# A change to a kernel

A Trainium2 kernel in Tile. Each change is traced through the code before it is run; then its result is given, and at the end why.

## The inputs

From the reference program:

~~~python
kernel_name = 'mk_conv_seq_d2_conv_nchw64_685f7f'
~~~

The reference program's inputs, by name, type and shape:

~~~text
x: float32 [32, 64, 56, 56]
L0_conv_W2: float32 [8, 8, 36]
L0_conv_b2: float32 [64]
L0_conv_W3: float32 [8, 8, 120]
L0_conv_b3: float32 [64]
L0_conv_beta2: float32 [1, 64, 1, 1]
L0_conv_beta3: float32 [1, 64, 1, 1]
L1_conv_w_inside: float32 [64, 64, 1, 1]
L1_conv_gamma1: float32 [64]
L1_conv_beta1: float32 [64]
L1_conv_mean1: float32 [64]
L1_conv_var1: float32 [64]
L1_conv_w_dw: float32 [64, 1, 3, 3]
L1_conv_gamma2: float32 [64]
L1_conv_beta2: float32 [64]
L1_conv_mean2: float32 [64]
L1_conv_var2: float32 [64]
~~~

## The kernel

This version passes the check below.

~~~python
from contextlib import ExitStack
import numpy as np
import concourse.bass as bass
import concourse.tile as tile
from concourse import mybir
from concourse._compat import with_exitstack
FP = mybir.dt.float32
AF = mybir.ActivationFunctionType
ALU = mybir.AluOpType
AX = mybir.AxisListType
PSUM = bass.MemoryType.PSUM
G = 8
CPG = 8
C = G * CPG
CRED = C // 2
H = W = 56
N = H * W
CH = 7 * W
NCH = N // CH
HALF = NCH // 2
QT = 128
NQ = N // QT
TAIL = N - NQ * QT
BANK = 512
QB = 32
QW = N // 4
NBL = -(-QW // QB)
CG = C + 1
PER = BANK // CG
NK = 3
AUX = (NBL - NK * PER) * CG
NPC = -(-N // (BANK - AUX))
PCH = -(-N // NPC)
PCS = [(p, min(PCH, N - p)) for p in range(0, N, PCH)]
NROT = 6
EXT = CPG + NROT - 1
GM = 3
EPS = 1e-5
CONV3_SCALE = 0.1
STEPS = [
    (0, [0, 2, 4, 5]),
    (1, [0, 2, 4, 1]),
    (2, [0, 2, 4, 5]),
    (3, [0, 2, 4, 1]),
    (4, []),
]
NSLOT = 4
NRND = 5
NPROD = sum(1 + len(bs) for _, bs in STEPS)
PERM = np.array([(h * 4 + gl) * CPG + i for h in range(2) for i in range(CPG) for gl in range(4)])
COLS = ["b2", "beta2_0", "b3", "beta3_0", "gamma2", "beta2", "mean2", "var2"]
ROWS = ["beta2_0", "beta3_0", "gamma1", "beta1", "mean1", "var1"]
@with_exitstack
def tile_poly_conv_attention(
    ctx: ExitStack,
    tc: tile.TileContext,
    x: bass.AP,
    wpoly: bass.AP,
    wi: bass.AP,
    wd: bass.AP,
    cols: bass.AP,
    rows: bass.AP,
    out: bass.AP,
):
    nc = tc.nc
    B = out.shape[0]
    NP = B // 2
    IT = 2 * NQ + 1
    before = {}
    def pin(i):
        i = getattr(i, "ins", i)
        if i.engine in before:
            tc.add_manual_dep(
                i,
                before[i.engine],
                mybir.DependencyInfo(mybir.DependencyClass.NoSync, mybir.DependencyReason.DATA),
                reason="order",
            )
        before[i.engine] = i.name
    class Pinned:
        def __init__(self, eng):
            self.eng = eng
        def __getattr__(self, op):
            f = getattr(self.eng, op)
            def call(*args, **kw):
                i = f(*args, **kw)
                pin(i)
                return i
            return call
    pe, dve, act, pool, sync = map(Pinned, (nc.tensor, nc.vector, nc.scalar, nc.gpsimd, nc.sync))
    const = ctx.enter_context(tc.tile_pool(name="const", bufs=1))
    xp = ctx.enter_context(tc.tile_pool(name="xp", bufs=2))
    prp = ctx.enter_context(tc.tile_pool(name="prp", bufs=8))
    yp = ctx.enter_context(tc.tile_pool(name="yp", bufs=1))
    thp = ctx.enter_context(tc.tile_pool(name="thp", bufs=1))
    ep = ctx.enter_context(tc.tile_pool(name="ep", bufs=5))
    rp = ctx.enter_context(tc.tile_pool(name="rp", bufs=1))
    sp = ctx.enter_context(tc.tile_pool(name="sp", bufs=5))
    ps = ctx.enter_context(tc.tile_pool(name="ps", bufs=1, space=PSUM))
    pa = ctx.enter_context(tc.tile_pool(name="pa", bufs=1, space=PSUM))
    px = ctx.enter_context(tc.tile_pool(name="px", bufs=1, space=PSUM))
    wq = const.tile([128, NRND, 2, 32], FP, name="wq")
    w4 = const.tile([128, 128], FP, name="w4")
    at = 0
    for s, (_, bs) in enumerate(STEPS):
        for h in range(2) if s < NSLOT else ():
            act.dma_start(
                out=wq[s::NSLOT, :, h, :],
                in_=wpoly[h * 32 : h * 32 + 32, at : at + NRND, h * 32 : h * 32 + 32],
            )
        if s == NSLOT:
            act.dma_start(out=w4, in_=wpoly[:, at, :])
        at += 1 + len(bs)
    colt = const.tile([128, len(COLS)], FP, name="colt")
    wdt = const.tile([128, 9], FP, name="wdt")
    wit = const.tile([128, C], FP, name="wit")
    rowt = const.tile([128, len(ROWS), C], FP, name="rowt")
    act.dma_start(out=rowt, in_=rows.partition_broadcast(128))
    for half in (0, C):
        act.dma_start(out=colt[half : half + C, :], in_=cols)
        act.dma_start(out=wdt[half : half + C, :], in_=wd)
        act.dma_start(out=wit[half : half + C, :], in_=wi)
    ax = px.tile([128, BANK], FP, name="ax")
    dve.memset(ax, 0.0)
    tt = const.tile([128, N], FP, name="tt")
    gq = const.tile([128, 2, NQ, 2, CG], FP, name="gq")
    gx = const.tile([128, 2, CG], FP, name="gx")
    pool.memset(gq[:, :, :, :, C:].rearrange("p a q j c -> p (a q j) c"), 1.0)
    pool.memset(gx[:, :, C:], 1.0)
    def col(name):
        return colt[:, COLS.index(name) : COLS.index(name) + 1]
    def row(name):
        return rowt[:, ROWS.index(name), :]
    def rsqrt_eps(name, var, n):
        v = const.tile([128, n], FP, name=f"v_{name}")
        dve.tensor_scalar(v, var, EPS, None, ALU.add)
        s = const.tile([128, n], FP, name=f"s_{name}")
        act.activation(s, v, AF.Sqrt)
        r = const.tile([128, n], FP, name=f"r_{name}")
        dve.reciprocal(r, s)
        h = const.tile([128, n], FP, name=f"h_{name}")
        dve.tensor_tensor(h, r, r, ALU.mult)
        dve.tensor_tensor(h, h, v, ALU.mult)
        dve.tensor_scalar(h, h, -0.5, 1.5, ALU.mult, ALU.add)
        dve.tensor_tensor(r, r, h, ALU.mult)
        return r
    b3row = const.tile([128, C], FP, name="b3row")
    dve.tensor_scalar(b3row, row("beta3_0"), CONV3_SCALE, None, ALU.mult)
    for k in range(NRND):
        by = row("beta2_0") if k == 0 else b3row
        w = wq[:, k, :, :].rearrange("p h o -> p (h o)")
        dve.tensor_tensor(w, w, by, ALU.mult)
    for half in (0, C):
        w = w4[:, half : half + C]
        dve.tensor_tensor(w, w, row("beta2_0"), ALU.mult)
    bias0 = const.tile([128, 1], FP, name="bias0")
    dve.tensor_tensor(bias0, col("b3"), col("beta3_0"), ALU.mult)
    dve.tensor_scalar(bias0, bias0, CONV3_SCALE, None, ALU.mult)
    t0 = const.tile([128, 1], FP, name="t0")
    dve.tensor_tensor(t0, col("b2"), col("beta2_0"), ALU.mult)
    dve.tensor_tensor(bias0, bias0, t0, ALU.add)
    s1 = rsqrt_eps("bn1", row("var1"), C)
    dve.tensor_tensor(s1, s1, row("gamma1"), ALU.mult)
    dve.tensor_tensor(wit, wit, s1, ALU.mult)
    bias1 = const.tile([128, C], FP, name="bias1")
    dve.tensor_tensor(bias1, row("mean1"), s1, ALU.mult)
    dve.tensor_tensor(bias1, row("beta1"), bias1, ALU.subtract)
    bias1r = const.tile([128, GM, C], FP, name="bias1r")
    for k in range(GM):
        dve.tensor_copy(bias1r[:, k, :], bias1)
    s2 = rsqrt_eps("bn2", col("var2"), 1)
    dve.tensor_tensor(s2, s2, col("gamma2"), ALU.mult)
    dve.tensor_scalar(wdt, wdt, s2, W / H, ALU.mult, ALU.mult)
    bias2 = const.tile([128, 1], FP, name="bias2")
    dve.tensor_tensor(bias2, col("mean2"), s2, ALU.mult)
    dve.tensor_tensor(bias2, col("beta2"), bias2, ALU.subtract)
    yt = yp.tile([128, 2, N], FP, name="y")
    ys = [yt[:, p, :] for p in range(2)]
    prods = {}
    NB = 8
    BR = H // NB
    stored = set()
    LOADS = {
        "0": [(0, 1, 0, 0)],
        "a": [(0, 1, 0, 1)],
        "2": [(0, 1, 2, 0)],
        "4": [(0, 1, 4, 0)],
        "b": [(0, 2, 5, 0), (1, 2, 1, 0)],
    }
    ROOM = {"q": 8, "pr": 17, "xc": 2}
    taken = dict.fromkeys(ROOM, 0)
    def products(n, c, ks, eng):
        p0, w = PCS[c]
        ident = f"{n}_{c}_{ks[0]}"
        def load(name, k):
            t = xp.tile(
                [128, PCH], FP, name=f"x{name}_{ident}_{k}",
                tag="x0" if name == "0" else "xs", bufs=5 if name == "0" else 8,
            )
            for s0, every, d, grow in LOADS[name]:
                src = bass.AP(
                    x.tensor,
                    ((4 * n + k) * EXT + d) * 4 * N + p0,
                    [[N, 32], [grow * 4 * N, NSLOT // every], [1, w]],
                )
                sync.dma_start(out=t[s0::every, :w] if every > 1 else t[:, :w], in_=src)
            return t[:, :w]
        x0 = {}
        rounds = [{}]
        both = []
        prods[n, c, ks] = rounds, both
        yield "q", len(ks)
        for k in ks:
            x0[k] = load("0", k)
            xa = load("a", k)
            q = prp.tile([128, PCH], FP, name=f"q_{ident}_{k}", tag="q", bufs=ROOM["q"])[:, :w]
            eng.tensor_tensor(q, x0[k], xa, ALU.mult)
            rounds[0][k] = q
        for r, of in enumerate(("0", "2", "4", "b")):
            rounds.append({})
            yield "pr", len(ks)
            for k in ks:
                xr = x0[k] if of == "0" else load(of, k)
                p = prp.tile([128, PCH], FP, name=f"p_{ident}_{k}_{r}", tag="pr", bufs=ROOM["pr"])[:, :w]
                eng.tensor_tensor(p, rounds[0][k], xr, ALU.mult)
                rounds[-1][k] = p
        at = slice(ks[0] * 32, ks[-1] * 32 + 32)
        yield "xc", 1
        yield "pr", 1
        for d in (0, 4):
            t = xp.tile([128, PCH], FP, name=f"xc{d}_{ident}", tag=f"xc{d}", bufs=ROOM["xc"])
            for k in ks:
                src = bass.AP(x.tensor, ((4 * n + k) * EXT + d) * 4 * N + p0, [[N, 32], [1, w]])
                sync.dma_start(out=t[k * 32 : k * 32 + 32, :w], in_=src)
            both.append(t[at, :w])
        p4 = prp.tile([128, PCH], FP, name=f"p4_{ident}", tag="pr", bufs=ROOM["pr"])[at, :w]
        eng.tensor_tensor(p4, both[0], both[1], ALU.mult)
        rounds.append({k: p4 for k in ks})
    feeds = []
    def advance():
        while feeds:
            gen, need = feeds[0]
            if need is None:
                need = next(gen, False)
                if need is False:
                    feeds.pop(0)
                    continue
            feeds[0] = gen, need
            tag, m = need
            if taken[tag] + m > ROOM[tag]:
                return
            taken[tag] += m
            feeds[0] = gen, None
    def feed(n, c, ks, eng):
        feeds.append((products(n, c, ks, eng), None))
    def clear():
        dve.memset(ax[:, AUX:], 0.0)
    def poly(n, c, ks, rs):
        p0, w = PCS[c]
        rounds = prods[n, c, ks][0]
        at = slice(ks[0] * 32, ks[-1] * 32 + 32)
        for r in rs:
            for k in ks:
                pe.matmul(
                    out=ax[k * 32 : k * 32 + 32, AUX : AUX + w],
                    lhsT=wq[:, r, k % 2, :] if r < NRND else w4[at, k * 32 : k * 32 + 32],
                    rhs=rounds[r][k],
                    start=False,
                    stop=(r == NRND),
                    skip_group_check=True,
                )
            taken["pr" if r else "q"] -= 1 if r == NRND else len(ks)
    def poly_out(n, c, ks):
        p0, w = PCS[c]
        at = slice(ks[0] * 32, ks[-1] * 32 + 32)
        assert all((n - 2, b) in stored for b in range(NB) if n > 1 and b * BR * W < p0 + w)
        xc = prods.pop((n, c, ks))[1][0]
        taken["xc"] -= 1
        dve.scalar_tensor_tensor(
            ys[n % 2][at, p0 : p0 + w], ax[at, AUX : AUX + w], bias0[at], xc, ALU.add, ALU.add
        )
    ths = {}
    def load_theta(b):
        y = ys[b // 2 % 2]
        p0 = (b % 2) * C
        th = thp.tile([128, N], FP, name=f"th_{b}", tag=f"th{b % 2}")
        for r in range(4):
            sync.dma_start(out=th[r * 32 : r * 32 + 32, :], in_=y[p0 : p0 + CRED, :])
        ths[b] = th
    def g_in(n, qs, j):
        y = ys[n % 2]
        kr = slice(j * C, j * C + C)
        for i, q in enumerate(qs):
            pr = slice(0, 128) if q < NQ else kr
            pe.matmul(
                out=ax[pr, AUX + i * C : AUX + i * C + C],
                lhsT=y[kr, q * QT : min(N, q * QT + QT)],
                rhs=wit[kr, :],
                start=False,
                stop=True,
                skip_group_check=True,
            )
    def g_out(n, qs, j):
        if qs[0] < NQ:
            m = len(qs)
            dst = gq[:, n % 2, qs[0] : qs[0] + m, j, :C]
            src = ax[:, AUX : AUX + m * C].rearrange("p (q c) -> p q c", c=C)
            by = bias1r[:, :m, :]
        else:
            at = slice(j * C, j * C + C)
            dst, src, by = gx[at, n % 2, :C], ax[at, AUX : AUX + C], bias1[at, :]
        dve.tensor_tensor(dst, src, by, ALU.add)
        dve.tensor_scalar(dst, dst, 0.0, 6.0, ALU.max, ALU.min)
    def tile_at(t):
        n, r = divmod(t, IT)
        return n, (0 if r < NQ else 2 if r == NQ else 1), r % (NQ + 1)
    es = {}
    stats = {}
    avs = {}
    def scores(t, half):
        n, kind, q = tile_at(t)
        if half == 0:
            es[t] = ep.tile([128, N], FP, name=f"e_{t}", tag="e")
            mx = sp.tile([128, 2], FP, name=f"mx_{t}", tag="mx")
            nm = sp.tile([128, 1], FP, name=f"nm_{t}", tag="nm")
            z = sp.tile([128, 1], FP, name=f"z_{t}", tag="z")
            rz = sp.tile([128, 1], FP, name=f"rz_{t}", tag="rz")
            stats[t] = mx, nm, z, rz
        p = ps.tile([128, HALF, BANK], FP, name=f"ps_{t}_{half}", tag="ps")
        for j in range(HALF):
            r = j * 32
            c = half * HALF + j
            for i in (0, 1) if kind == 2 else (kind,):
                th = ths[2 * n + i][r : r + CRED, :]
                o0, k0, m = (i * C, NQ * QT, TAIL) if kind == 2 else (0, q * QT, QT)
                pe.matmul(
                    out=p[o0 : o0 + m, j, :CH],
                    lhsT=th[:, k0 : k0 + m],
                    rhs=th[:, bass.ts(c, CH)],
                    start=True,
                    stop=True,
                )
        e = es[t][:, half * HALF * CH : (half + 1) * HALF * CH]
        dve.tensor_scalar(
            e.rearrange("p (j c) -> p j c", c=CH), p[:, :, :CH], 1.0, None, ALU.mult, ALU.max,
            accum_out=stats[t][0][:, half : half + 1],
        )
    def first_softmax(t):
        mx, nm, z, _ = stats[t]
        dve.tensor_reduce(nm, mx, AX.X, ALU.max, negate=True)
        act.activation(es[t], es[t], AF.Exp, bias=nm, scale=1.0, accum_out=z)
    def second_softmax(t):
        _, _, z, rz = stats.pop(t)
        dve.reciprocal(rz, z)
        act.activation(es[t], es[t], AF.Exp, scale=rz)
    def block(av, i):
        if i < NK * PER:
            return av[:, i // PER, i % PER * CG : (i % PER + 1) * CG]
        return ax[:, (i - NK * PER) * CG : (i - NK * PER + 1) * CG]
    def attend(t, b, part):
        n, kind, q = tile_at(t)
        e = es[t]
        rows_ = slice((b % 2) * C, (b % 2) * C + C) if kind == 2 else slice(0, 128)
        g = gx[rows_, n % 2, :] if kind == 2 else gq[:, n % 2, q, kind, :]
        first = kind == b % 2 == 0 and q == 0 or kind == 2 and b % 2 == 1
        last = kind == 2 and b % 2 == 0 or kind == b % 2 == 1 and q == NQ - 1
        if first and part == 0:
            avs[b] = pa.tile([128, NK, BANK], FP, name=f"av_{b}", tag="av")
        for i in range(0, 2 * PER) if part == 0 else range(2 * PER, NBL):
            o = block(avs[b], i)
            for j in range(4):
                q0 = j * QW + min(i * QB, QW - QB)
                pe.matmul(
                    out=o[j * 32 : j * 32 + 32, :],
                    lhsT=e[rows_, q0 : q0 + QB],
                    rhs=g,
                    start=first and i < NK * PER and i % PER == 0,
                    stop=last,
                    skip_group_check=True,
                )
    nums = {}
    def take(b, k):
        if k == 0:
            nums[b] = rp.tile([128, 2, NBL, QB], FP, name=f"num_{b}", tag="num")
        i0, i1 = k * PER, min(NBL, (k + 1) * PER)
        src = avs[b][:, k, :] if k < NK else ax
        src = src[:, : (i1 - i0) * CG].rearrange("p (i c) -> p i c", c=CG)
        rd = sp.tile([128, PER, 1], FP, name=f"rd_{b}_{k}", tag="rd")[:, : i1 - i0, :]
        dve.reciprocal(rd, src[:, :, C:])
        dve.tensor_tensor(
            nums[b][:, :, i0:i1, :],
            src[:, :, :C].rearrange("p i (h c) -> p h i c", h=2),
            rd.unsqueeze(1).to_broadcast([128, 2, i1 - i0, QB]),
            ALU.mult,
        )
        if k == NK:
            dve.memset(ax[:, :AUX], 0.0)
            del avs[b]
    def turn(b, h):
        if h == 0:
            tr = rp.tile([128, 2, QW], FP, name=f"tr_{b}", tag="tr")
            nums[b] = nums[b], tr
        num, tr = nums[b]
        dve.transpose(
            tr[:, h, : QW - QW % QB], num[:, h, : NBL - 1, :].rearrange("p i c -> p (i c)")
        )
        dve.transpose(tr[:, h, QW - QB :], num[:, h, NBL - 1, :])
    def place(b):
        _, tr = nums.pop(b)
        for h in range(2):
            o0 = (b % 2) * C + h * 32
            for j in range(4):
                sync.dma_start(
                    out=tt[o0 : o0 + 32, bass.ts(j, QW)], in_=tr[j * 32 : j * 32 + 32, h, :]
                )
    TAPS = [(4, 1, 1)] + [(k, *divmod(k, 3)) for k in range(9) if k != 4]
    def conv_step(n, i):
        b, i = divmod(i, 9)
        k, dy, dx = TAPS[i]
        y = ys[n % 2]
        blk = y[:, bass.ts(b, BR * W)]
        if i == 0:
            dve.tensor_scalar(blk, blk, bias2, None, ALU.add)
        r0, r1 = max(b * BR, 1 - dy), min(b * BR + BR, H + 1 - dy)
        x0, x1 = max(0, 1 - dx), min(W, W + 1 - dx)
        yr = y.rearrange("p (r w) -> p r w", w=W)[:, r0:r1, x0:x1]
        tr = tt.rearrange("p (r w) -> p r w", w=W)
        dve.scalar_tensor_tensor(
            yr,
            tr[:, r0 + dy - 1 : r1 + dy - 1, x0 + dx - 1 : x1 + dx - 1],
            wdt[:, k : k + 1],
            yr,
            ALU.mult,
            ALU.add,
        )
        if i == 8:
            stored.add((n, b))
            sync.dma_start(
                out=out[2 * n : 2 * n + 2].rearrange("b c n -> (b c) n")[:, bass.ts(b, BR * W)],
                in_=blk,
            )
    beside = {}
    def put(t, at, what):
        beside.setdefault((t, at), []).append(what)
    def run(t, at):
        for f in beside.pop((t, at), []):
            f()
    LAG = 3
    ALL, ONE, TWO = (0, 1, 2, 3), (0, 1), (2, 3)
    last = NP * IT
    def unit(hs, todo, out_):
        def go():
            todo()
            if out_ is not None:
                out_()
                clear()
        put(hs // 2, f"aux{hs % 2}", go)
    def poly_unit(n, c, ks, slots):
        per = (NRND + 1) // len(slots)
        for i, hs in enumerate(slots):
            rs = range(i * per, i * per + per)
            unit(
                hs,
                lambda rs=rs: poly(n, c, ks, rs),
                (lambda: poly_out(n, c, ks)) if i == len(slots) - 1 else None,
            )
    def g_unit(n, qs, j, hs):
        unit(hs, lambda: g_in(n, qs, j), lambda: g_out(n, qs, j))
    GS = [list(range(q, min(q + GM, NQ))) for q in range(0, NQ, GM)] + [[NQ]]
    def ready(qs):
        end = min(N, (qs[-1] + 1) * QT)
        return next(c for c, (p, w) in enumerate(PCS) if p + w >= end)
    put(-1, "aux0", lambda: [feed(0, c, ONE, dve) for c in range(NPC)])
    for c in range(NPC):
        for r in range(NRND + 1):
            put(-1, "aux0", advance)
            put(-1, "aux0", lambda c=c, r=r: poly(0, c, ONE, [r]))
        put(-1, "aux0", advance)
        put(-1, "aux0", lambda c=c: poly_out(0, c, ONE))
        put(-1, "aux0", clear)
        if c == NPC - 1:
            put(-1, "aux0", lambda: load_theta(0))
        for qs in GS:
            if ready(qs) == c:
                g_unit(0, qs, 0, -2)
    put(0, "feed", lambda: [feed(0, c, TWO, pool) for c in range(NPC)])
    for c in range(NPC):
        poly_unit(0, c, TWO, [2 * c + 2, 2 * c + 3])
    put(NPC + 1, "loads", lambda: load_theta(1))
    for i, qs in enumerate(GS):
        g_unit(0, qs, 1, 2 * NPC + 2 + i)
    for n in range(NP):
        base = n * IT
        if n:
            put(base + 2, "loads", lambda n=n: load_theta(2 * n + 1))
        if n + 1 < NP:
            todo = []
            for c in range(NPC):
                todo += [(c, i) for i in range(3)]
                todo += [(qs, j) for qs in GS for j in range(2) if ready(qs) == c]
            hs0 = 2 * base + (2 * NPC + 2 + len(GS) if n == 0 else 20)
            hs1 = 2 * (base + IT) - 3
            at = [hs0 + i * (hs1 - hs0) // (len(todo) - 1) for i in range(len(todo))]
            slots = {}
            for what, hs in zip(todo, at):
                if isinstance(what[0], int):
                    slots.setdefault(what[0], []).append(hs)
            for what, hs in zip(todo, at):
                if isinstance(what[0], list):
                    g_unit(n + 1, *what, hs)
                elif what[1] == 0:
                    poly_unit(n + 1, what[0], ALL, slots[what[0]])
            put(slots[NPC - 1][-1] // 2 + 1, "loads", lambda n=n: load_theta(2 * n + 2))
            put(
                base + (NPC if n == 0 else 3), "feed",
                lambda n=n: [feed(n + 1, c, ALL, pool) for c in range(NPC)],
            )
        for b, end in ((2 * n, base + NQ), (2 * n + 1, base + IT - 1)):
            t = end + LAG
            put(t + 2, "gap0", lambda b=b: turn(b, 0))
            put(t + 2, "gap1", lambda b=b: turn(b, 1))
            put(t + 3 if b % 2 else base + 43, "loads", lambda b=b: place(b))
        t = base + IT + LAG + 4
        for i in range(9 * NB):
            k = i // 3 if i < 27 else 9 + (i - 27) // 2
            put(t + k, "gap1" if (i % 3 == 2 if i < 27 else i % 2 == 0) else "gap0",
                lambda n=n, i=i: conv_step(n, i))
    run(-1, "aux0")
    t = 0
    while t < last + LAG or beside:
        u = t - LAG
        new, old = t < last, 0 <= u < last
        todo = []
        if old:
            n, kind, q = tile_at(u)
            todo = [2 * n, 2 * n + 1] if kind == 2 else [2 * n + kind]
        run(t, "loads")
        run(t, "feed")
        advance()
        if new:
            scores(t, 0)
        run(t, "gap0")
        if old:
            attend(u, todo[0], 0)
        run(t, "aux0")
        if new:
            scores(t, 1)
            first_softmax(t)
        if 0 <= t - 1 < last:
            second_softmax(t - 1)
        run(t, "gap1")
        if old:
            attend(u, todo[0], 1)
        run(t, "aux1")
        if old and (kind == 2 or kind == 1 and q == NQ - 1):
            for k in range(NK + 1):
                if kind == 2 or k < 2:
                    take(todo[0], k)
                else:
                    put(t + 1, "gap0", lambda b=todo[0], k=k: take(b, k))
        if len(todo) == 2:
            attend(u, todo[1], 0)
            attend(u, todo[1], 1)
        if old:
            del es[u]
        t += 1
def _poly_weights(w2, w3):
    i2, j2 = np.triu_indices(CPG)
    at2 = {ij: k for k, ij in enumerate(zip(i2.tolist(), j2.tolist()))}
    t3 = [(i, j, k) for i in range(CPG) for j in range(i, CPG) for k in range(j, CPG)]
    at3 = {ijk: k for k, ijk in enumerate(t3)}
    wts = np.zeros((2, 2, CPG, 4, NPROD, 2, 2, CPG, 4), np.float32)
    seen = set()
    p = 0
    def place(w, at, p, offsets):
        for i in range(CPG):
            m = tuple(sorted((i + o) % CPG for o in offsets))
            if m in seen:
                continue
            seen.add(m)
            for img in range(2):
                for g in range(G):
                    h, gl = divmod(g, 4)
                    wts[img, h, i, gl, p, img, h, :, gl] = w[g, :, at[m]]
    for a, bs in STEPS:
        place(w2, at2, p, (0, a))
        for k, b in enumerate(bs):
            place(w3, at3, p + 1 + k, (0, a, b))
        p += 1 + len(bs)
    assert len(seen) == len(at2) + len(at3)
    return wts.reshape(128, NPROD, 128)
def kernel(**inputs):
    import concourse.bacc as _bacc
    from concourse.bass_utils import run_bass_kernel_spmd as _run
    a = {k: np.asarray(v) for k, v in inputs.items()}
    B = a["x"].shape[0]
    xg = a["x"].reshape(B, 2, 4, CPG, N).transpose(0, 1, 3, 2, 4)
    xg = np.concatenate([xg, xg[:, :, : EXT - CPG]], axis=2).reshape(B, 2, EXT * 4, N)
    vec = {
        "b2": a["L0_conv_b2"],
        "b3": a["L0_conv_b3"],
        "beta2_0": a["L0_conv_beta2"].reshape(C),
        "beta3_0": a["L0_conv_beta3"].reshape(C),
        **{k: a[f"L1_conv_{k}"] for k in ("gamma1", "beta1", "mean1", "var1")},
        **{k: a[f"L1_conv_{k}"] for k in ("gamma2", "beta2", "mean2", "var2")},
    }
    vec = {k: v[PERM] for k, v in vec.items()}
    arrays = {
        "x": xg,
        "wpoly": _poly_weights(a["L0_conv_W2"], a["L0_conv_W3"]),
        "wi": a["L1_conv_w_inside"].reshape(C, C)[PERM][:, PERM].T,
        "wd": a["L1_conv_w_dw"].reshape(C, 9)[PERM],
        "cols": np.stack([vec[k] for k in COLS], axis=1),
        "rows": np.stack([vec[k] for k in ROWS], axis=0),
    }
    arrays = {f"in_{k}_dram": np.ascontiguousarray(v) for k, v in arrays.items()}
    nc = _bacc.Bacc("TRN2", target_bir_lowering=False, num_devices=1)
    args = [
        nc.dram_tensor(k, v.shape, mybir.dt.from_np(v.dtype), kind="ExternalInput").ap()
        for k, v in arrays.items()
    ]
    args.append(nc.dram_tensor("out_0_dram", (B, C, N), FP, kind="ExternalOutput").ap())
    with tile.TileContext(nc) as tc:
        tile_poly_conv_attention(tc, *args)
    r = _run(nc, [arrays], core_ids=[0])
    got = r.results[0]["out_0_dram"]
    res = np.empty_like(got)
    res[:, PERM] = got
    return res.reshape(B, C, H, W)
~~~

## The check

Each version is built for the chip and then run in the instruction-level simulator with its race detector on. The run must end, and the outputs must be finite and agree with the reference within bounds. A version can fail by a data race, a semaphore race, a deadlock, NaN or inf, wrong values, a read of memory that it has not written, or a refusal by the build. The simulator fills memory that was never written with NaN and refuses most reads of bytes that still belong to an earlier tile. Tile gives a tile its slot at its first write; tiles of one tag take their slots in the order in which the code first writes them, while other ready work may be reordered; a deadlock over slots is found when the kernel is built.

## Change 1, to the kernel above

~~~diff
--- before.py
+++ after.py
@@ -93,7 +93,7 @@
     prp = ctx.enter_context(tc.tile_pool(name="prp", bufs=8))
     yp = ctx.enter_context(tc.tile_pool(name="yp", bufs=1))
     thp = ctx.enter_context(tc.tile_pool(name="thp", bufs=1))
-    ep = ctx.enter_context(tc.tile_pool(name="ep", bufs=5))
+    ep = ctx.enter_context(tc.tile_pool(name="ep", bufs=4))
     rp = ctx.enter_context(tc.tile_pool(name="rp", bufs=1))
     sp = ctx.enter_context(tc.tile_pool(name="sp", bufs=5))
     ps = ctx.enter_context(tc.tile_pool(name="ps", bufs=1, space=PSUM))
@@ -113,13 +113,14 @@
         at += 1 + len(bs)
     colt = const.tile([128, len(COLS)], FP, name="colt")
     wdt = const.tile([128, 9], FP, name="wdt")
-    wit = const.tile([128, C], FP, name="wit")
+    wit = const.tile([128, 2, C], FP, name="wit")
+    dve.memset(wit, 0.0)
     rowt = const.tile([128, len(ROWS), C], FP, name="rowt")
     act.dma_start(out=rowt, in_=rows.partition_broadcast(128))
     for half in (0, C):
         act.dma_start(out=colt[half : half + C, :], in_=cols)
         act.dma_start(out=wdt[half : half + C, :], in_=wd)
-        act.dma_start(out=wit[half : half + C, :], in_=wi)
+        act.dma_start(out=wit[half : half + C, half // C, :], in_=wi)
     ax = px.tile([128, BANK], FP, name="ax")
     dve.memset(ax, 0.0)
     tt = const.tile([128, N], FP, name="tt")
@@ -161,7 +162,8 @@
     dve.tensor_tensor(bias0, bias0, t0, ALU.add)
     s1 = rsqrt_eps("bn1", row("var1"), C)
     dve.tensor_tensor(s1, s1, row("gamma1"), ALU.mult)
-    dve.tensor_tensor(wit, wit, s1, ALU.mult)
+    for j in range(2):
+        dve.tensor_tensor(wit[:, j, :], wit[:, j, :], s1, ALU.mult)
     bias1 = const.tile([128, C], FP, name="bias1")
     dve.tensor_tensor(bias1, row("mean1"), s1, ALU.mult)
     dve.tensor_tensor(bias1, row("beta1"), bias1, ALU.subtract)
@@ -187,7 +189,7 @@
         "4": [(0, 1, 4, 0)],
         "b": [(0, 2, 5, 0), (1, 2, 1, 0)],
     }
-    ROOM = {"q": 8, "pr": 17, "xc": 2}
+    ROOM = {"q": 8, "pr": 20, "xc": 2}
     taken = dict.fromkeys(ROOM, 0)
     def products(n, c, ks, eng):
         p0, w = PCS[c]
@@ -195,7 +197,7 @@
         def load(name, k):
             t = xp.tile(
                 [128, PCH], FP, name=f"x{name}_{ident}_{k}",
-                tag="x0" if name == "0" else "xs", bufs=5 if name == "0" else 8,
+                tag="x0" if name == "0" else "xs", bufs=7 if name == "0" else 13,
             )
             for s0, every, d, grow in LOADS[name]:
                 src = bass.AP(
@@ -227,12 +229,15 @@
         at = slice(ks[0] * 32, ks[-1] * 32 + 32)
         yield "xc", 1
         yield "pr", 1
-        for d in (0, 4):
-            t = xp.tile([128, PCH], FP, name=f"xc{d}_{ident}", tag=f"xc{d}", bufs=ROOM["xc"])
-            for k in ks:
-                src = bass.AP(x.tensor, ((4 * n + k) * EXT + d) * 4 * N + p0, [[N, 32], [1, w]])
-                sync.dma_start(out=t[k * 32 : k * 32 + 32, :w], in_=src)
-            both.append(t[at, :w])
+        t = xp.tile([128, 2, PCH], FP, name=f"xc_{ident}", tag="xc", bufs=ROOM["xc"])
+        for d in range(2):
+            src = bass.AP(
+                x.tensor,
+                ((4 * n + ks[0]) * EXT + 4 * d) * 4 * N + p0,
+                [[EXT * 4 * N, len(ks)], [N, 32], [1, w]],
+            )
+            sync.dma_start(out=t[at, d, :w], in_=src)
+        both += [t[at, 0, :w], t[at, 1, :w]]
         p4 = prp.tile([128, PCH], FP, name=f"p4_{ident}", tag="pr", bufs=ROOM["pr"])[at, :w]
         eng.tensor_tensor(p4, both[0], both[1], ALU.mult)
         rounds.append({k: p4 for k in ks})
@@ -253,31 +258,42 @@
             feeds[0] = gen, None
     def feed(n, c, ks, eng):
         feeds.append((products(n, c, ks, eng), None))
-    def clear():
-        dve.memset(ax[:, AUX:], 0.0)
-    def poly(n, c, ks, rs):
+    FOR_POLY, FOR_G = range(2)
+    def prepare(what):
+        if what == FOR_POLY:
+            dve.memset(ax[:, AUX:], 0.0)
+        if what == FOR_G:
+            dve.tensor_copy(
+                ax[:, AUX : AUX + GM * C].rearrange("p (q c) -> p q c", c=C), bias1r
+            )
+    def poly(n, c, ks, rs, acc=None):
         p0, w = PCS[c]
         rounds = prods[n, c, ks][0]
+        own = acc is not None
+        if not own:
+            acc = ax[:, AUX:]
         at = slice(ks[0] * 32, ks[-1] * 32 + 32)
         for r in rs:
             for k in ks:
                 pe.matmul(
-                    out=ax[k * 32 : k * 32 + 32, AUX : AUX + w],
+                    out=acc[k * 32 : k * 32 + 32, :w],
                     lhsT=wq[:, r, k % 2, :] if r < NRND else w4[at, k * 32 : k * 32 + 32],
                     rhs=rounds[r][k],
-                    start=False,
+                    start=own and r == 0,
                     stop=(r == NRND),
                     skip_group_check=True,
                 )
             taken["pr" if r else "q"] -= 1 if r == NRND else len(ks)
-    def poly_out(n, c, ks):
+    def poly_out(n, c, ks, acc=None):
+        if acc is None:
+            acc = ax[:, AUX:]
         p0, w = PCS[c]
         at = slice(ks[0] * 32, ks[-1] * 32 + 32)
         assert all((n - 2, b) in stored for b in range(NB) if n > 1 and b * BR * W < p0 + w)
         xc = prods.pop((n, c, ks))[1][0]
         taken["xc"] -= 1
         dve.scalar_tensor_tensor(
-            ys[n % 2][at, p0 : p0 + w], ax[at, AUX : AUX + w], bias0[at], xc, ALU.add, ALU.add
+            ys[n % 2][at, p0 : p0 + w], acc[at, :w], bias0[at], xc, ALU.add, ALU.add
         )
     ths = {}
     def load_theta(b):
@@ -289,28 +305,26 @@
         ths[b] = th
     def g_in(n, qs, j):
         y = ys[n % 2]
-        kr = slice(j * C, j * C + C)
         for i, q in enumerate(qs):
-            pr = slice(0, 128) if q < NQ else kr
-            pe.matmul(
-                out=ax[pr, AUX + i * C : AUX + i * C + C],
-                lhsT=y[kr, q * QT : min(N, q * QT + QT)],
-                rhs=wit[kr, :],
-                start=False,
-                stop=True,
-                skip_group_check=True,
-            )
+            for k in range(4) if q < NQ else (2 * j, 2 * j + 1):
+                p0 = q * QT + (k if q < NQ else k - 2 * j) * 32
+                pe.matmul(
+                    out=ax[k * 32 : k * 32 + 32, AUX + i * C : AUX + i * C + C],
+                    lhsT=y[:, p0 : p0 + 32],
+                    rhs=wit[:, j, :],
+                    start=False,
+                    stop=True,
+                    skip_group_check=True,
+                )
     def g_out(n, qs, j):
         if qs[0] < NQ:
             m = len(qs)
             dst = gq[:, n % 2, qs[0] : qs[0] + m, j, :C]
             src = ax[:, AUX : AUX + m * C].rearrange("p (q c) -> p q c", c=C)
-            by = bias1r[:, :m, :]
         else:
             at = slice(j * C, j * C + C)
-            dst, src, by = gx[at, n % 2, :C], ax[at, AUX : AUX + C], bias1[at, :]
-        dve.tensor_tensor(dst, src, by, ALU.add)
-        dve.tensor_scalar(dst, dst, 0.0, 6.0, ALU.max, ALU.min)
+            dst, src = gx[at, n % 2, :C], ax[at, AUX : AUX + C]
+        dve.tensor_scalar(dst, src, 0.0, 6.0, ALU.max, ALU.min)
     def tile_at(t):
         n, r = divmod(t, IT)
         return n, (0 if r < NQ else 2 if r == NQ else 1), r % (NQ + 1)
@@ -448,41 +462,66 @@
     LAG = 3
     ALL, ONE, TWO = (0, 1, 2, 3), (0, 1), (2, 3)
     last = NP * IT
-    def unit(hs, todo, out_):
-        def go():
-            todo()
-            if out_ is not None:
-                out_()
-                clear()
-        put(hs // 2, f"aux{hs % 2}", go)
+    units = []
+    def unit(hs, what, todo, out_):
+        units.append((hs, what, todo, out_))
+    def place_units():
+        units.sort(key=lambda u: u[0])
+        for i, (hs, what, todo, out_) in enumerate(units):
+            then = units[i + 1][1] if i + 1 < len(units) else None
+            def go(todo=todo, out_=out_, then=then):
+                todo()
+                if out_ is not None:
+                    out_()
+                    prepare(then)
+            put(hs // 2, f"aux{hs % 2}", go)
     def poly_unit(n, c, ks, slots):
         per = (NRND + 1) // len(slots)
         for i, hs in enumerate(slots):
             rs = range(i * per, i * per + per)
             unit(
                 hs,
+                FOR_POLY,
                 lambda rs=rs: poly(n, c, ks, rs),
                 (lambda: poly_out(n, c, ks)) if i == len(slots) - 1 else None,
             )
     def g_unit(n, qs, j, hs):
-        unit(hs, lambda: g_in(n, qs, j), lambda: g_out(n, qs, j))
+        unit(hs, FOR_G, lambda: g_in(n, qs, j), lambda: g_out(n, qs, j))
     GS = [list(range(q, min(q + GM, NQ))) for q in range(0, NQ, GM)] + [[NQ]]
     def ready(qs):
         end = min(N, (qs[-1] + 1) * QT)
         return next(c for c, (p, w) in enumerate(PCS) if p + w >= end)
     put(-1, "aux0", lambda: [feed(0, c, ONE, dve) for c in range(NPC)])
-    for c in range(NPC):
+    put(-1, "aux0", lambda: prepare(FOR_G))
+    banks = {}
+    def bank(c):
+        k, r = divmod(c, HALF + NK)
+        if r == 0:
+            t = ps.tile([128, HALF, BANK], FP, name=f"pp_{k}", tag="ps")
+            banks.update({k * (HALF + NK) + i: t[:, i, :] for i in range(HALF)})
+        if r == HALF:
+            t = pa.tile([128, NK, BANK], FP, name=f"pq_{k}", tag="av")
+            banks.update({k * (HALF + NK) + HALF + i: t[:, i, :] for i in range(NK)})
+        return banks[c]
+    def first_poly(c):
+        acc = bank(c)
         for r in range(NRND + 1):
-            put(-1, "aux0", advance)
-            put(-1, "aux0", lambda c=c, r=r: poly(0, c, ONE, [r]))
-        put(-1, "aux0", advance)
-        put(-1, "aux0", lambda c=c: poly_out(0, c, ONE))
-        put(-1, "aux0", clear)
-        if c == NPC - 1:
-            put(-1, "aux0", lambda: load_theta(0))
+            advance()
+            poly(0, c, ONE, [r], acc)
+        advance()
+        poly_out(0, c, ONE, acc)
+    def first_g(c):
         for qs in GS:
             if ready(qs) == c:
-                g_unit(0, qs, 0, -2)
+                g_in(0, qs, 0)
+                g_out(0, qs, 0)
+                prepare(FOR_G if qs[0] < NQ else FOR_POLY)
+    for c in range(NPC):
+        put(-1, "aux0", lambda c=c: first_poly(c))
+        if c:
+            put(-1, "aux0", lambda c=c: first_g(c - 1))
+    put(-1, "aux0", lambda: load_theta(0))
+    put(-1, "aux0", lambda: first_g(NPC - 1))
     put(0, "feed", lambda: [feed(0, c, TWO, pool) for c in range(NPC)])
     for c in range(NPC):
         poly_unit(0, c, TWO, [2 * c + 2, 2 * c + 3])
@@ -525,6 +564,7 @@
             k = i // 3 if i < 27 else 9 + (i - 27) // 2
             put(t + k, "gap1" if (i % 3 == 2 if i < 27 else i % 2 == 0) else "gap0",
                 lambda n=n, i=i: conv_step(n, i))
+    place_units()
     run(-1, "aux0")
     t = 0
     while t < last + LAG or beside:
~~~

### Trace

1. The diff in order.
 - `ep` goes from 5 to 4 buffers (tag "e").
 - `wit` becomes [128, 2, C], is zeroed, and gets `wi` at [0:64, 0] and [64:128, 1]. Its scaling loops over j.
 - ROOM "pr" goes to 20, "x0" bufs to 7, "xs" bufs to 13.
 - The tags xc0 and xc4 merge into one tag "xc" of shape [128, 2, PCH], with one DMA per d.
 - `clear` becomes `prepare`, which writes either zeros or `bias1r` into `ax[:, AUX:]`.
 - `poly`/`poly_out` accept an accumulator `acc`, with `start=own and r == 0`.
 - `g_in` contracts over all 128 partitions and makes 32-column outputs. `g_out` loses its bias add.
 - `unit` queues, and `place_units` picks the next `prepare`.
 - The prologue accumulates in banks from tags "ps" and "av", and runs `first_g` one chunk late.

2. Constants. NBL = 25, CG = 65, PER = 7, AUX = 4·65 = 260, so 252 columns remain. NPC = 13, PCH = 242, NQ = 24, TAIL = 64, HALF = 4. GM·C = 192 columns fit in 252. PSUM holds 4 + 3 + 1 = 8 banks as before.

3. Are four "e" slots enough? At trip t, `scores(t, 0)` writes e_t while e_{t-1}, e_{t-2} and e_{t-3} live. Trip t-1 ended with `attend` on e_{t-4} and `del es[u]`. At t = 4 the slot of e_0 is reused, and e_0's last reader was issued in trip 3. The live set is exactly four, so no cycle arises.

4. Space. One "e" buffer of 12,544 bytes goes. Ten buffers of 968 bytes come (9,680), and `wit` grows by 256. The "xc" total keeps two buffers of two halves. The sum falls.

5. Does the new xc load match its destination? For ONE, src is [2, 32, w] and the destination `t[at, d, :w]` is 64 partitions by w. The flattened order is k·32 + row, as in the removed loop. The surviving `load` already pairs a [32, 4, w] source with a 128-row tile, so a split leading dimension builds. For d = 1 the offset is 4·d = 4, the removed loop's second value. This closes.

6. The prologue banks. c = 0..3 take pp_0, 4..6 take pq_0, 7..10 take pp_1, 11..12 take pq_1. pp_1's first write follows `poly_out` of c = 0..3 in code order, and pq_1's follows c = 4..6. Later `ps_0_0` and `av_0` come after those last readers. For each bank r = 0 has `start=True` on k = 0 and k = 1, which write partitions 0-31 and 32-63. The Trainium skill's PSUM page puts the cleared region at bank × quadrant, so k = 1 does not clear k = 0. No slot cycle is seen.

7. The order of `prepare`. The prologue calls `prepare(FOR_G)` before the first group, repeats it after each group, and calls `prepare(FOR_POLY)` after [24]. The first queued unit is TWO's polynomial at hs = 2, which matches. `place_units` sorts stably, so each `then` names the following unit. A polynomial unit split over slots has `out_` only on its last slot, so its partial sum is not overwritten between slots.

8. Does the seed survive the matmul? `dve.tensor_copy` puts a nonzero bias into `ax`, and `g_in` uses `start=False`. The Trainium skill's PSUM page says VectorE writes do not set the written bits, and that a matmul without the first flag adds only where the bit is set. Before the first `first_g`, no matmul has written `ax`, because the polynomials now use the other banks. The earlier code seeded 0.0, correct under either bit state. If the bits start clear, the first groups lose their bias; if set, as after `nrt_init`, they keep it. The printed lines do not show the simulator's starting state, so this is a possible second fault.

9. `g_in` addressing. For q < 24, k = 0..3 gives p0 = q·128 + 32k, out partitions 32k..32k+31. For q = 24, j = 1, k = 2, 3 gives p0 = 3072 and 3104, out partitions 64-127. lhsT is [128, 32], rhs [128, 64], output [32, 64]; the shapes agree, and the start partition is a legal column tile.

10. Who writes the new operand's rows? The removed line read `y[kr, ...]` with `kr = slice(j * C, j * C + C)`. The new line reads `lhsT=y[:, p0 : p0 + 32]`, all 128 partitions. For n = 0, j = 0 the call is in the prologue: `first_g(c - 1)`, after `first_poly(c)`. `first_poly` calls `poly_out(0, c, ONE, acc)`. There ks = (0, 1), so `at = slice(0, 64)`, and the write covers `ys[0][0:64, p0 : p0 + w]` only.

11. Does anything else write partitions 64-127 of `ys[0]` first? `yt = yp.tile([128, 2, N], ...)` has no memset. The other writers are `poly_out` for TWO, in units at hs = 2c+2 and 2c+3, trips 1 to 13, and, far later, `conv_step` and `poly_out` for ALL at even n from 2 on. `run(-1, "aux0")` executes before the loop. PE instructions are chained by `pin`, so these prologue matmuls stay ahead of TWO's. TWO's write cannot move ahead of an earlier read it overlaps.

12. First trip of that code. c = 1 runs `first_g(0)`. PCS[0] is (0, 242), and group [0, 1, 2] ends at 384, ready at c = 1, so nothing is done. c = 2 runs `first_g(1)`, issuing q = 0, k = 0, with lhsT = y[0:128, 0:32]. Rows 64-127 of those columns have no writer. The same holds for every q up to the last group [24], columns 3072-3135.

13. Does the zero half of `wit` mask it? `wit[64:128, 0, :]` is 0.0 from the memset, kept at zero by s1. That cancels finite garbage, but never-written SBUF holds NaN here, and 0 · NaN is NaN in the sum. The matmul reads unwritten bytes on every schedule. For n ≥ 1 the ALL chunks write all partitions, and j = 1 for n = 0 comes after TWO, so only this first pass is exposed.

14. Weighing. The unwritten rows of `y` in the prologue are read with certainty and before any output. The seed on unset bits is only possible. The forecast is a failure by a read of never-written memory; its NaN may instead be what is reported.

Verdict before the run: it reads memory that it has not written, or goes out of bounds (chance of passing: 4 in 100).

### Result

The version read memory that it had not written, or went out of bounds.

~~~text
RuntimeError: Attempt to read data for sbuf tensor y_170 (id: 29) accessed memory that's partially uninitialized
~~~

## Trying a fix

Steps 10 to 13 found it: y_170 is `yt`, partially uninitialized because partitions 64-127 of `ys[0]` are unwritten when `lhsT=y[:, p0 : p0 + 32]` reads them. The repair supplies finite zeros there, and sets the written bits that step 8 leaves unproven for the bias seed.

~~~diff
--- before.py
+++ after.py
@@ -178,4 +178,13 @@
     dve.tensor_tensor(bias2, col("beta2"), bias2, ALU.subtract)
     yt = yp.tile([128, 2, N], FP, name="y")
+    dve.memset(yt[C:, 0, :], 0.0)
+    pe.matmul(
+        out=ax,
+        lhsT=yt[C:, 0, :128],
+        rhs=yt[C:, 0, :BANK],
+        start=True,
+        stop=True,
+        skip_group_check=True,
+    )
     ys = [yt[:, p, :] for p in range(2)]
     prods = {}
~~~

The memset gives every upper-half read in the first pass a zero, and TWO's `poly_out` replaces it before j = 1 uses it. The zero matmul covers all 512 columns and four quadrants of `ax`, so bits are set before the first `bias1r` seed. No tile is added, so the space total stays. What remains is a fault hidden behind the stop: wrong values from the seeding order, or a race in the merged xc loads. Neither shows in the recount. Chance of passing: 86 in 100.

The patched version passed the check.

The run confirms that the uninitialized read is gone and that the check passes; the patched version was not run on a chip. The memset cures the fault: the rows are finite before the first read, and TWO's `poly_out` replaces them later. Nothing of the change is given up, and no other place needs mending. The zero matmul into `ax` was not tested alone, so the run does not prove that it was needed.

## Why change 1 failed

The deciding rule is the check's: every byte that a plain matmul reads from its operands must have been written. That the multiplier `wit[64:128, 0, :]` is zero does not satisfy it. Before the change, `y[kr, ...]` kept the prologue's reads, all with j = 0, to the 64 rows that ONE had written.

On a chip, finite leftovers would cancel against the zero weights, while NaN or inf bits there would reach the sums. What SBUF then holds is not shown, so harm is unclear (not run).

The trace in hindsight. Steps 10 to 13 decided it and hold. A slip: step 1 says `g_in` "makes 32-column outputs"; each output is 32 partitions by 64 columns, as step 9 has it. Step 8 is also too wide in saying that "the first groups lose their bias": with the bits clear only the first group, [0, 1, 2], would, since its own matmuls set the bits of all 192 columns in all four quadrants.

Step 8 left the bias seed open, resting on a starting state of the written bits that is not printed. The results do not settle it: the first run stopped with the uninitialized read, and the patched version does not have that doubt. Its added matmul covers all of `ax` with `start=True`, so it sets the bits of all 512 columns in the four quadrants before the first `prepare(FOR_G)`, and it writes zeros, so the bank still starts from 0.0.

To carry over. When a matmul's contraction is widened from half the partitions to all of them with zero weights on the other half, check who has written that half of the other operand before the first call, the prologue included.
